# A change to a kernel

A Trainium2 kernel in Tile for eight cores. Each change is traced through the code before it is run; then its result is given, and at the end why.

## The inputs

From the reference program:

~~~python
kernel_name = 'mk_seq_preln_d1_jaxref_r8_dd3721'
_drawn_inputs = setup_float32
def setup_float32(seed: int=0):
    np.random.seed(seed)
    _w = jnp.asarray
    def _L0_attn_setup():
        import jax, jax.numpy as jnp
        import numpy as np
        B, L, D_IN, D_OUT, H, WIN = (1, 256, 128, 128, 16, 64)
        D_H = D_OUT // H
        key = jax.random.key(0)
        ks = jax.random.split(key, 5)
        s = 0.02
        return {'x': jax.random.normal(ks[0], (B, L, D_IN), dtype=jnp.float32), 'Wq': jax.random.normal(ks[1], (D_IN, D_OUT), dtype=jnp.float32) * s, 'Wk': jax.random.normal(ks[2], (D_IN, D_OUT), dtype=jnp.float32) * s, 'Wv': jax.random.normal(ks[3], (D_IN, D_OUT), dtype=jnp.float32) * s, 'Wo': jax.random.normal(ks[4], (D_OUT, D_IN), dtype=jnp.float32) * s}
    _L0_attn_in = _L0_attn_setup()
    def _L0_ffn_setup():
        import jax, jax.numpy as jnp
        import numpy as np
        TOP_K = 2
        CAPACITY_FACTOR = 1.0
        key = jax.random.key(0)
        ks = jax.random.split(key, 4)
        sl, bs, hs, ffn, E = (256, 8, 128, 512, 8)
        x = jax.random.normal(ks[0], (sl, bs, hs), dtype=jnp.float32)
        w_router = jax.random.normal(ks[1], (hs, E), dtype=jnp.float32) * 0.02
        w1 = jax.random.normal(ks[2], (E, hs, ffn), dtype=jnp.float32) * 0.02
        w2 = jax.random.normal(ks[3], (E, ffn, hs), dtype=jnp.float32) * 0.02
        bias = jnp.zeros((1, 1, hs), dtype=jnp.float32)
        return {'x': x, 'w_router': w_router, 'w1': w1, 'w2': w2, 'bias': bias}
    _L0_ffn_in = _L0_ffn_setup()
    _d = {'L0_attn_x': _L0_attn_in['x'], 'L0_attn_Wq': _L0_attn_in['Wq'], 'L0_attn_Wk': _L0_attn_in['Wk'], 'L0_attn_Wv': _L0_attn_in['Wv'], 'L0_attn_Wo': _L0_attn_in['Wo'], 'L0_ffn_w_router': _L0_ffn_in['w_router'], 'L0_ffn_w1': _L0_ffn_in['w1'], 'L0_ffn_w2': _L0_ffn_in['w2'], 'L0_ffn_bias': _L0_ffn_in['bias']}
    _x0 = _d['L0_attn_x']
    _d['L0_attn_x'] = jax.random.normal(jax.random.fold_in(jax.random.key(0), 1), (8, 1024, 128), dtype=_x0.dtype)
    del _x0
    return _d
def setup_float32(seed=0):
    import zlib
    import numpy as np
    out = dict(_drawn_inputs(seed))
    spreads = {'L0_ffn_bias': (0.0, 0.1)}
    factors = {'L0_attn_Wq': 8.0,
     'L0_attn_Wk': 8.0,
     'L0_attn_Wv': 8.0,
     'L0_attn_Wo': 7.971,
     'L0_ffn_w_router': 5.303,
     'L0_ffn_w1': 4.756,
     'L0_ffn_w2': 4.689}
    for name, (base, spread) in spreads.items():
        noise = np.random.default_rng([zlib.crc32(name.encode()), seed]).standard_normal(out[name].shape)
        drawn = base * np.exp(spread * noise) if base else spread * noise
        out[name] = jnp.asarray(drawn.astype(out[name].dtype))
    for name, factor in factors.items():
        out[name] = (out[name] * factor).astype(out[name].dtype)
    return out
def setup_inputs():
    return {k: jnp.asarray(v).astype(jnp.bfloat16) for k, v in setup_float32(0).items()}
~~~

## The kernel

This version passes the check below. Parts that the changes do not touch are left out, as marked.

~~~python
import ml_dtypes
import numpy as np
import concourse.bass as bass
from concourse import mybir
F32 = mybir.dt.float32
BF16 = mybir.dt.bfloat16
F16 = mybir.dt.float16
ALU = mybir.AluOpType
AF = mybir.ActivationFunctionType
AX = mybir.AxisListType
CORES = ("core_a", "core_b", "hbm")
SSCALE = 2.0**-16
def input_shard_spec():
    return {"L0_attn_x": (CORES, None, None)}
def _consts():
    p = np.arange(128)
    s = p // 32
    i = p % 32
    ident = np.eye(128)
    selT = (i[:, None] == i[None, :]).astype(np.float32)
    c = np.arange(96)
    age = c[None, :] - i[:, None]
    tri = np.where((age >= 0) & (age < 64), 0.0, -30000.0)
    tri4 = np.tile(tri, (1, 4))
    hm = np.repeat(((p // 8) % 4)[:, None] == np.arange(4)[None, :], 32, axis=1)
    vm = np.repeat(s[:, None] == np.arange(4)[None, :], 8, axis=1)
    ca = np.concatenate([ident, selT, tri4, hm, vm], 1).astype(np.float16)
    iota = np.tile((1000 + np.arange(128))[None, :], (128, 1))
    lstrict = (p[:, None] < p[None, :]).astype(np.float32)
    cb = np.concatenate([lstrict, iota], 1).astype(np.float16)
    tb = np.tile(-1e-6 * np.arange(8), (128, 2))
    cf = tb.astype(np.float32)
    sones = (((np.arange(32) // 8)[None, :] == s[:, None]) * SSCALE).astype(ml_dtypes.bfloat16)
    lt = np.repeat((np.arange(8)[None, :] < np.arange(8)[:, None]), 8, axis=1)
    j = np.arange(192)
    ok = (j[None, :] > p[:, None]) & (j[None, :] <= p[:, None] + 64)
    fm = np.where(np.stack([ok & (j[None, :] >= 64), ok] + [ok] * 6), 0.0, -1.0)
    fm = fm.reshape(4, 2, 128, 192).transpose(0, 2, 1, 3).reshape(4, 128, 384)
    return ca, cb, cf, sones, lt.astype(np.float32), fm.astype(np.float32)
def kernel(tc, ins, outs):
    nc = tc.nc
    x, out = ins["L0_attn_x"], outs[0]
    pid = nc.sync.partition_id()
    ca_d, cb_d, cf_d, so_d, lt_d, fm_d = [nc.inline_tensor(a, name=f"cst{k}") for k, a in enumerate(_consts())]
    Q = range(4)
    ET = mybir.EngineType
    with (
        tc.tile_pool(name="w", bufs=1) as wp,
        tc.tile_pool(name="act", bufs=1) as ap,
        tc.tile_pool(name="tmp", bufs=2) as tp,
        tc.tile_pool(name="psb", bufs=2, space=bass.MemoryType.PSUM) as pb,
        tc.tile_pool(name="psa", bufs=2, space=bass.MemoryType.PSUM) as pa,
        tc.tile_pool(name="pss", bufs=2, space=bass.MemoryType.PSUM) as pss,
    ):
        big = lambda: pb.tile([128, 2, 512], F32, name="big")
        accb = lambda: pa.tile([128, 512], F32, name="accb")
        sm = lambda: pss.tile([128, 512], F32, name="sm")
        sm16 = lambda: pss.tile([128, 1024], F16, name="sm16", tag="sm")
        xv = x[0].rearrange("(q p c) d -> p q c d", q=4, c=2)
        xsa = ap.tile([128, 4, 2, 128], BF16, name="xs")
        xs = [xsa[:, q] for q in Q]
        ca = wp.tile([128, 800], F16, name="ca")
        cf = wp.tile([128, 16], F32, name="cf")
        cb = wp.tile([128, 256], F16, name="cb")
        sones = wp.tile([128, 32], BF16, name="sones")
        wqkv = [wp.tile([128, 128], BF16, name=f"wqkv{k}") for k in range(4)]
        wr = wp.tile([128, 8], BF16, name="wr")
        bias = wp.tile([128, 128], BF16, name="bias")
        lt = wp.tile([128, 64], F32, name="lt")
        w1 = wp.tile([128, 8, 512], BF16, name="w1")
        w2 = wp.tile([128, 8, 4, 128], BF16, name="w2")
        nc.sync.dma_start(out=xs[0], in_=xv[:, 0])
        nc.scalar.dma_start(out=ca[:, 0:128], in_=ca_d[:, 0:128])
        nc.sync.dma_start(out=xs[1], in_=xv[:, 1])
        nc.scalar.dma_start(out=wqkv[0][:], in_=ins["L0_attn_Wq"][:, :])
        nc.sync.dma_start(out=wqkv[1][:], in_=ins["L0_attn_Wk"][:, :])
        nc.scalar.preload_act_table_set("natural_log_exp_and_others")
        nc.sync.dma_start(out=wqkv[2][:], in_=ins["L0_attn_Wv"][:, :])
        nc.sync.dma_start(out=ca[:, 128:800], in_=ca_d[:, 128:800])
        nc.sync.dma_start(out=xs[2], in_=xv[:, 2])
        nc.sync.dma_start(out=xs[3], in_=xv[:, 3])
        nc.sync.dma_start(out=sones[:], in_=so_d[:, :])
        nc.sync.dma_start(out=wqkv[3][:], in_=ins["L0_attn_Wo"][:, :])
        nc.sync.dma_start(out=wr[:], in_=ins["L0_ffn_w_router"][:, :])
        nc.sync.dma_start(out=cf[:], in_=cf_d[:, :])
        nc.sync.dma_start(out=cb[:], in_=cb_d[:, :])
        nc.sync.dma_start(out=bias[:], in_=ins["L0_ffn_bias"][0].broadcast_to([128, 128]))
        nc.sync.dma_start(out=lt[:], in_=lt_d[bass.ds(pid, 1), :].broadcast_to([128, 64]))
        for e2 in range(2):
            es = slice(4 * e2, 4 * e2 + 4)
            nc.sync.dma_start(out=w1[:, es], in_=ins["L0_ffn_w1"][es].rearrange("e h f -> h e f"))
        for e2 in range(2):
            es = slice(4 * e2, 4 * e2 + 4)
            nc.sync.dma_start(out=w2[:, es], in_=ins["L0_ffn_w2"][es].rearrange("e (f c) h -> f e c h", c=4))
        ident, selT, tri4 = ca[:, 0:128], ca[:, 128:256], ca[:, 256:640]
        hm = ca[:, 640:768].rearrange("p (s i) -> p s i", s=4)
        vm = ca[:, 768:800].rearrange("p (s d) -> p s d", s=4)
        lstrict, iota = cb[:, 0:128], [cb[:, 128:192], cb[:, 192:256]]
        ones = wp.tile([128, 128], F16, name="ones")
        mhalf = wp.tile([128, 2], F32, name="mhalf")
        nc.gpsimd.memset(mhalf[:], -0.5)
        eps = wp.tile([128, 1], F32, name="eps")
        nc.vector.memset(eps[:], 1e-5)
        nc.vector.memset(ones[:], 1.0)
        def bn(src):
            st = tp.tile([128, 2, 6], F32, name="st", bufs=4)
            mv = tp.tile([128, 2, 2], F32, name="mv", bufs=8)
            for c in range(2):
                nc.vector.bn_stats(out=st[:, c], in_=src[:, c])
            for c in range(2):
                nc.vector.bn_aggr(out=mv[:, c], in_=st[:, c])
            return mv
        def rstd_act(mv):
            r = tp.tile([128, 2], F32, name="rstd", bufs=8)
            nc.scalar.activation(r[:], mv[:, :, 1], AF.Ln, bias=eps[:])
            nc.scalar.activation(r[:], r[:], AF.Exp, scale=-0.5)
            return r
        def rstd_pool(mv):
            r = tp.tile([128, 2], F32, name="rstd", bufs=8)
            nc.gpsimd.tensor_scalar(out=r[:], in0=mv[:, :, 1], scalar1=1e-5, scalar2=None, op0=ALU.add)
            nc.gpsimd.tensor_tensor(out=r[:], in0=r[:], in1=mhalf[:], op=ALU.pow)
            return r
        def normalize(src, dst, mv, r):
            for c in range(2):
                nc.vector.tensor_scalar(
                    out=dst[:, c], in0=src[:, c], scalar1=mv[:, c, 0:1], scalar2=r[:, c : c + 1],
                    op0=ALU.subtract, op1=ALU.mult,
                )
        qT = [ap.tile([128, 320], F16, name=f"qT{q}") for q in Q]
        kx = [ap.tile([128, 8, 4, 32], F16, name=f"kx{q}") for q in Q]
        vx = [ap.tile([128, 8, 4, 4, 8], F16, name=f"vx{q}") for q in Q]
        kT = [ap.tile([128, 256], F16, name=f"kT{q}") for q in Q]
        vc = [ap.tile([128, 8, 4, 8], F16, name=f"vc{q}") for q in Q]
        xnT = [ap.tile([128, 256], F16, name=f"xnT{q}") for q in Q]
        nc.gpsimd.memset(qT[3][:, 256:320], 0.0)
        S = {}
        zr = wp.tile([128, 512], F16, name="zr")
# ... lines 138 to 141 left out
        def h_bn(q):
            S["mv", q] = bn(xs[q])
        def h_rs(q):
            S["r", q] = rstd_act(S["mv", q])
        def h_norm(q):
            xn = tp.tile([128, 2, 128], F16, name="xn", bufs=3)
            normalize(xs[q], xn, S["mv", q], S["r", q])
            S["xn", q] = xn
        def h_T(q):
            ps = sm16()
            for c in range(2):
                nc.tensor.transpose(ps[:, c * 128 : (c + 1) * 128], S["xn", q][:, c], ident)
            S["hps", q] = ps
        def h_xt(q):
            nc.vector.tensor_copy(
                out=xnT[q][:].rearrange("p (t c) -> p c t", c=2),
                in_=S["hps", q][:, 0:256].rearrange("p (c t) -> p c t", c=2),
            )
        def h_qk(q):
            ps = sm()
            S["qk", q] = ps
            nc.tensor.matmul(ps[:, 0:256], wqkv[0][:], xnT[q][:], start=True, stop=True)
            nc.tensor.matmul(ps[:, 256:512], wqkv[1][:], xnT[q][:], start=True, stop=True)
        def h_cp(q):
            ps = S["qk", q]
            nc.scalar.copy(kT[q][:], ps[:, 256:512])
            nc.scalar.copy(qT[q][:, 0:256], ps[:, 0:256])
            if q:
                nc.gpsimd.tensor_copy(out=qT[q - 1][:, 256:320], in_=qT[q][:, 0:64])
        def h_kx(q, lo=0, n=8):
            sh = [128, n, 4, 32]
            nc.vector.tensor_tensor(
                out=kx[q][:, lo : lo + n],
                in0=kT[q][:].rearrange("p (b i) -> p b i", i=32)[:, lo : lo + n].unsqueeze(2).broadcast_to(sh),
                in1=hm.unsqueeze(1).broadcast_to(sh), op=ALU.mult,
            )
        def h_v(q):
            ps = sm()
            for b in range(8):
                for s in range(4):
                    nc.tensor.matmul(
                        ps[32 * s : 32 * s + 32, 32 * b : 32 * b + 32], xnT[q][:, 32 * b : 32 * b + 32],
                        wqkv[2][:].rearrange("p (g s d) -> p g s d", g=4, s=4)[:, :, s], start=True, stop=True,
                    )
            S["v", q] = ps
        def h_vc(q, dve=False):
            ps = S["v", q]
            if dve:
                nc.vector.tensor_copy(out=vc[q][:].rearrange("p b g d -> p (b g d)"), in_=ps[:, 0:256])
            else:
                nc.scalar.copy(vc[q][:].rearrange("p b g d -> p (b g d)"), ps[:, 0:256])
        def h_vx(q):
            sh = [128, 32, 4, 8]
            nc.vector.tensor_tensor(
                out=vx[q][:].rearrange("p b g s d -> p (b g) s d"),
                in0=vc[q][:].rearrange("p b g d -> p (b g) d").unsqueeze(2).broadcast_to(sh),
                in1=vm.unsqueeze(1).broadcast_to(sh), op=ALU.mult,
            )
# ... lines 200 to 203 left out
        def sc(G, gp):
            q, u = divmod(G, 2)
            ps = big()
            S["sc", G, gp] = ps
            for gg in range(2):
                r = quads[2 * gp + gg]
                nc.tensor.matmul(
                    ps[:, gg, 0:384].rearrange("p (j k c) -> p j k c", j=4, k=3)[:, :, 0:3:2],
                    selT[r], tri2[r], start=True, stop=False, skip_group_check=True,
                )
            for j in range(4):
                b = 4 * u + j
                for gg in range(2):
                    r = quads[2 * gp + gg]
                    nc.tensor.matmul(
                        ps[:, gg, j * 96 : (j + 1) * 96], kx[q][r, b].rearrange("p s i -> p (s i)"),
                        qT[q][r, b * 32 : b * 32 + 96], start=False, stop=True, skip_group_check=True,
                    )
        def ex_(G, gp):
            P = tp.tile([128, 2, 384], BF16, name="P", bufs=6)
            nc.scalar.activation(P[:], S["sc", G, gp][:, :, 0:384], AF.Exp, scale=8.0**-0.5)
            S["P", G, gp] = P
        def pv(G):
            q, u = divmod(G, 2)
            Ps = [S["P", G, 0], S["P", G, 1]]
            if G == 0:
                acc[0] = accb()
            if u == 1 and q < 3:
                acc[q + 1] = accb()
            for j in range(4):
                b = 4 * u + j
                gb = 8 * q + b
                for qq in (q, q + 1):
                    lo, hi = max(32 * gb, 256 * qq), min(32 * gb + 96, 256 * qq + 256)
                    if lo >= hi or qq > 3:
                        continue
                    for k in range(2):
                        for g in range(4):
                            lhsT = vx[q][:, b, g].rearrange("p s d -> p (s d)") if k == 0 else sones[:]
                            oo = k * 256 - 256 * qq
                            nc.tensor.matmul(
                                acc[qq][quads[g], lo + oo : hi + oo], lhsT,
                                Ps[g // 2][:, g % 2, j * 96 + lo - 32 * gb : j * 96 + hi - 32 * gb],
                                start=(first[qq] < 4), stop=False, skip_group_check=True,
                            )
                            first[qq] += 1
        def warm(q, n):
            for k in range(n):
                nc.tensor.matmul(acc[q][:], zr[:, 0:128], zr[:], start=False, stop=False, skip_group_check=True)
        x2a = ap.tile([128, 4, 2, 128], F32, name="x2")
        xfa = ap.tile([128, 4, 2, 128], F16, name="xf")
        qva = ap.tile([128, 64, 2], F16, name="qv")
        x2, xf = [x2a[:, q] for q in Q], [xfa[:, q] for q in Q]
        sel = ap.tile([128, 4, 2, 8], F16, name="sel")
        lg = ap.tile([128, 4, 2, 8], F32, name="lg")
        m8 = ap.tile([128, 4, 2, 8], F32, name="m8")
        OHa = ap.tile([128, 4, 2, 8, 64], F16, name="OH")
        OH = [OHa[:, q] for q in Q]
        def p_ls(q):
            ls = tp.tile([128, 256], F32, name="ls", bufs=3)
            S["ls", q] = ls
            nc.scalar.activation(ls[:], acc[q][:, 256:512], AF.Ln)
            nc.scalar.activation(ls[:], ls[:], AF.Exp, scale=-1.0)
        def p_ctx(q):
            ls = S["ls", q]
            ctx = ap.tile([128, 256], F16, name=f"ctx{q}")
            nc.vector.scalar_tensor_tensor(
                out=ctx[:], in0=acc[q][:, 0:256], scalar=SSCALE, in1=ls[:], op0=ALU.mult, op1=ALU.mult
            )
            S["ctx", q] = ctx
        okr = ap.tile([128, 4, 256], F16, name="okr")
        bad = ap.tile([128, 1], mybir.dt.int32, name="bad")
        def p_chk(q):
            pr = tp.tile([128, 256], F32, name="pr")
            nc.vector.scalar_tensor_tensor(
                out=pr[:], in0=S["ls", q][:], scalar=2.0**60, in1=acc[q][:, 256:512], op0=ALU.min, op1=ALU.mult
            )
            nc.gpsimd.tensor_scalar(out=pr[:], in0=pr[:], scalar1=1.0, scalar2=None, op0=ALU.subtract)
            nc.gpsimd.tensor_tensor(out=pr[:], in0=pr[:], in1=pr[:], op=ALU.mult)
            nc.gpsimd.tensor_scalar(out=okr[:, q], in0=pr[:], scalar1=0.0025, scalar2=None, op0=ALU.is_le)
        def r_ok():
            ps = sm()
            for q in Q:
                nc.tensor.matmul(ps[:, 0:256], ones[:], okr[:, q], start=(q == 0), stop=(q == 3))
            nc.vector.tensor_reduce(out=bad[:], in_=ps[:, 0:256], axis=AX.X, op=ALU.min)
        def r_bad(redo):
            rv = nc.values_load(bad[0:1, 0:1], min_val=0, max_val=10000)
            with tc.If(rv < 5120):
                t1 = lambda n, shape, dt=F16: tp.tile([128, *shape], dt, name="bd" + n, bufs=1)
                B = big()
                qa, ka, na = t1("qa", [1024]), t1("ka", [1088]), t1("na", [1088])
                qq, kq, nq = t1("qq", [256]), t1("kq", [320]), t1("nq", [320])
                km, fm, v = t1("km", [4, 320]), t1("fm", [2, 192], F32), t1("v", [2, 128])
                sc_, mx, E = t1("sc", [4, 192], F32), t1("mx", [4], F32), t1("E", [4, 192])
                su, PT, cx, cT = t1("su", [4], F32), t1("PT", [2, 512]), t1("cx", [128]), t1("cT", [256])
                xsq, x2q, xfq, xfT = t1("xs", [2, 128]), t1("x2", [2, 128], F32), t1("xf", [2, 128]), t1("xT", [256])
                st, mv, r = t1("st", [2, 6], F32), t1("mv", [2, 2], F32), t1("r", [2], F32)
                lgq, mq, sq, qq2 = t1("lg", [16], F32), t1("m8", [16], F32), t1("se", [16]), t1("q2", [16, 2])
                tr = B[:, 1].bitcast(F16)
                with tc.For_i(0, 1):
                    nc.vector.memset(ka[:, 0:64], 0.0)
                    nc.vector.memset(na[:, 0:64], 0.0)
                    for q in Q:
                        nc.vector.tensor_copy(out=qa[:, 256 * q : 256 * q + 256], in_=qT[q][:, 0:256])
                        nc.vector.tensor_copy(out=ka[:, 256 * q + 64 : 256 * q + 320], in_=kT[q][:])
                        nc.vector.tensor_copy(out=na[:, 256 * q + 64 : 256 * q + 320], in_=xnT[q][:])
                with tc.For_i(0, 4) as q:
                    nc.sync.dma_start(out=fm[:].rearrange("p c j -> p (c j)"), in_=fm_d[bass.ds(q, 1)].rearrange("a p j -> (a p) j"))
                    nc.vector.tensor_copy(out=qq[:], in_=qa[:, bass.ds(q * 256, 256)])
                    nc.vector.tensor_copy(out=kq[:], in_=ka[:, bass.ds(q * 256, 320)])
                    nc.vector.tensor_copy(out=nq[:], in_=na[:, bass.ds(q * 256, 320)])
                    nc.vector.tensor_copy(out=xsq[:], in_=xsa[:, bass.ds(q, 1)].rearrange("p a c d -> p (a c) d"))
                    nc.vector.tensor_tensor(
                        out=km[:], in0=kq[:].unsqueeze(1).broadcast_to([128, 4, 320]),
                        in1=hm[:, :, 0:1].broadcast_to([128, 4, 320]), op=ALU.mult,
                    )
                    for c in range(2):
                        k0 = 128 * c
                        nc.tensor.matmul(B[:, 0, 0:128], nq[:, k0 : k0 + 128], wqkv[2][:], start=True, stop=True)
                        nc.tensor.matmul(B[0:64, 1, 0:128], nq[:, k0 + 128 : k0 + 192], wqkv[2][:], start=True, stop=True)
                        nc.vector.tensor_copy(out=v[:, 0], in_=B[:, 0, 0:128])
                        nc.vector.tensor_copy(out=v[0:64, 1], in_=B[0:64, 1, 0:128])
                        for g in range(4):
                            gs = slice(32 * g, 32 * g + 32)
                            for a in range(2):
                                nc.tensor.matmul(
                                    B[:, a, 0:384].rearrange("p (s j) -> p s j", s=2), qq[gs, k0 : k0 + 128],
                                    km[gs, 2 * a : 2 * a + 2, k0 : k0 + 192], start=True, stop=True,
                                )
                            for a in range(2):
                                nc.vector.scalar_tensor_tensor(
                                    out=sc_[:, 2 * a : 2 * a + 2], in0=fm[:, c].unsqueeze(1).broadcast_to([128, 2, 192]),
                                    scalar=1e30, in1=B[:, a, 0:384].rearrange("p (s j) -> p s j", s=2),
                                    op0=ALU.mult, op1=ALU.add,
                                )
                            nc.vector.tensor_reduce(out=mx[:], in_=sc_[:], axis=AX.X, op=ALU.max)
                            nc.vector.tensor_tensor(
                                out=sc_[:], in0=sc_[:], in1=mx[:].unsqueeze(2).broadcast_to([128, 4, 192]),
                                op=ALU.subtract,
                            )
                            nc.scalar.activation(sc_[:], sc_[:], AF.Exp, scale=8.0**-0.5)
                            nc.vector.tensor_reduce(out=su[:], in_=sc_[:], axis=AX.X, op=ALU.add)
                            nc.vector.reciprocal(out=su[:], in_=su[:])
                            nc.vector.tensor_tensor(
                                out=E[:], in0=sc_[:], in1=su[:].unsqueeze(2).broadcast_to([128, 4, 192]), op=ALU.mult
                            )
                            for s in range(4):
                                nc.tensor.transpose(tr[:, 128 * s : 128 * s + 128], E[:, s, 0:128], ident)
                                nc.tensor.transpose(tr[0:64, 512 + 128 * s : 640 + 128 * s], E[:, s, 128:192], ident)
                            nc.vector.tensor_copy(out=PT[:, 0], in_=tr[:, 0:512])
                            nc.vector.tensor_copy(out=PT[0:64, 1], in_=tr[0:64, 512:1024])
                            for s in range(4):
                                hs = slice(32 * g + 8 * s, 32 * g + 8 * s + 8)
                                ss = slice(128 * s, 128 * s + 128)
                                nc.tensor.matmul(
                                    B[:, 0, 8 * s : 8 * s + 8], PT[:, 0, ss], v[:, 0, hs], start=True, stop=False
                                )
                                nc.tensor.matmul(
                                    B[:, 0, 8 * s : 8 * s + 8], PT[0:64, 1, ss], v[0:64, 1, hs], start=False, stop=True
                                )
                            nc.vector.tensor_copy(out=cx[:, 32 * g : 32 * g + 32], in_=B[:, 0, 0:32])
                        nc.tensor.transpose(tr[:, 0:128], cx[:], ident)
                        nc.vector.tensor_copy(out=cT[:, k0 : k0 + 128], in_=tr[:, 0:128])
                    for c in range(2):
                        nc.tensor.matmul(
                            B[:, 0, c * 128 : c * 128 + 128], cT[:].rearrange("p (t c) -> p c t", c=2)[:, c], wqkv[3][:],
                            start=True, stop=True,
                        )
                    nc.vector.tensor_tensor(
                        out=x2q[:], in0=B[:, 0, 0:256].rearrange("p (c d) -> p c d", c=2), in1=xsq[:], op=ALU.add
                    )
                    for c in range(2):
# ... lines 376 to 378 left out
                    nc.scalar.activation(r[:], mv[:, :, 1], AF.Ln, bias=eps[:])
                    nc.scalar.activation(r[:], r[:], AF.Exp, scale=-0.5)
                    normalize(x2q, xfq, mv, r)
                    nc.vector.tensor_copy(out=xfa[:, bass.ds(q, 1)].rearrange("p a c d -> p (a c) d"), in_=xfq[:])
                    nc.vector.tensor_tensor(
                        out=x2a[:, bass.ds(q, 1)].rearrange("p a c d -> p (a c) d"), in0=x2q[:],
                        in1=bias[:].unsqueeze(1).broadcast_to([128, 2, 128]), op=ALU.add,
                    )
                    for c in range(2):
                        nc.tensor.transpose(tr[:, 128 * c : 128 * c + 128], xfq[:, c], ident)
                    nc.vector.tensor_copy(out=xfT[:], in_=tr[:, 0:256])
                    for c in range(2):
                        nc.tensor.matmul(
# ... lines 392 to 420 left out
        def p_wo(q):
            ps = sm()
            S["pps", q] = ps
            for c in range(2):
                nc.tensor.matmul(
                    ps[:, c * 128 : c * 128 + 128], S["ctx", q][:].rearrange("p (t c) -> p c t", c=2)[:, c], wqkv[3][:],
                    start=True, stop=True,
                )
        def p_res(q):
            ps = S["pps", q]
            nc.vector.tensor_tensor(
                out=x2[q], in0=ps[:, 0:256].rearrange("p (c d) -> p c d", c=2), in1=xs[q], op=ALU.add
            )
            S["mv2", q] = bn(x2[q])
            S["r2", q] = rstd_pool(S["mv2", q])
        def p_norm(q):
            normalize(x2[q], xf[q], S["mv2", q], S["r2", q])
            nc.gpsimd.tensor_tensor(
                out=x2[q], in0=x2[q], in1=bias[:].unsqueeze(1).broadcast_to([128, 2, 128]), op=ALU.add
            )
        def p_T(q):
            xt_ps = S["pps", q][:, 256:384].bitcast(F16)
            for c in range(2):
                nc.tensor.transpose(xt_ps[:, c * 128 : (c + 1) * 128], xf[q][:, c], ident)
        def p_xf(q):
            ps = S["pps", q]
            xfT = tp.tile([128, 256], F16, name="xfT")
            S["xfT", q] = xfT
            nc.vector.tensor_copy(out=xfT[:], in_=ps[:, 256:384].bitcast(F16))
        def p_lg(q):
            ps = S["pps", q]
            xfT = S["xfT", q]
            for c in range(2):
                nc.tensor.matmul(
                    ps[:, 384 + c * 8 : 392 + c * 8], xfT[:, c * 128 : (c + 1) * 128], wr[:], start=True, stop=True
                )
        def p_rt(q):
            ps = S["pps", q]
            nc.vector.tensor_tensor(
                out=lg[:, q], in0=ps[:, 384:400].rearrange("p (c e) -> p c e", c=2),
                in1=cf[:].rearrange("p (c e) -> p c e", c=2), op=ALU.add,
            )
            for c in range(2):
                nc.vector.max(out=m8[:, q, c], in_=lg[:, q, c])
            nc.vector.tensor_tensor(
                out=sel[:, q], in0=lg[:, q], in1=m8[:, q, :, 1:2].broadcast_to([128, 2, 8]), op=ALU.is_ge
            )
        def p_rk(q):
            ps = S["pps", q]
            nc.tensor.matmul(
                ps[:, 448:464], lstrict, sel[:, q].rearrange("p c e -> p (c e)"), start=True, stop=True
            )
        def p_qv(q):
            ps = S["pps", q]
            qv = qva[:, 16 * q : 16 * q + 16]
            nc.vector.scalar_tensor_tensor(
                out=qv, in0=sel[:, q].rearrange("p c e -> p (c e)").unsqueeze(2).broadcast_to([128, 16, 2]), scalar=1000.0, in1=ps[:, 448:464].unsqueeze(2).broadcast_to([128, 16, 2]),
                op0=ALU.mult, op1=ALU.add,
            )
        def p_oh(q, eng=None):
            qv = qva[:, 16 * q : 16 * q + 16]
            (eng or nc.vector).tensor_tensor(
                out=OH[q].rearrange("p c e (j k) -> p (c e) j k", k=2), in0=qv.unsqueeze(2).broadcast_to([128, 16, 32, 2]),
                in1=iota[0].rearrange("p (j k) -> p j k", k=2).unsqueeze(1).broadcast_to([128, 16, 32, 2]), op=ALU.is_equal,
            )
        W16 = ap.tile([128, 64, 2], F16, name="W16")
        ct = ap.tile([128, 8], F32, name="ct")
        ovf = ap.tile([128, 5], mybir.dt.int32, name="ovf")
        cts = ap.tile([128, 8, 8], F32, name="cts")
        rks = ap.tile([128, 64], F32, name="rks")
        ex = ap.tile([128, 8, 8], F32, name="rex")
        def r_cnt():
            cps = sm()
            S["cps"] = cps
            nc.tensor.matmul(cps[:, 0:64], ones[:], sel[:].rearrange("p q c e -> p (q c e)"), start=True, stop=True)
        def r_send(cc, recv):
            cps = S["cps"]
            nc.vector.tensor_reduce(
                out=ct[:], in_=cps[:, 0:64].rearrange("p (a e) -> p e a", e=8), axis=AX.X, op=ALU.add
            )
            S["inc"] = cc.remote_dma_broadcast_einops(cts[:], ct[:], remote_sem=recv, repeat="R p f -> S p R f")
        def r_flag():
            nc.vector.tensor_reduce(
                out=ovf[:, 0:4], in_=S["cps"][:, 0:64].rearrange("p (q a) -> p q a", q=4), axis=AX.X, op=ALU.max
            )
            nc.vector.tensor_reduce(out=ovf[:, 4:5], in_=S["cps"][:, 0:64], axis=AX.X, op=ALU.max)
        def r_over():
            rv = nc.values_load(ovf[0:1, 4:5], min_val=0, max_val=128)
            with tc.If(rv > 64):
                op = lambda n, *shape: tp.tile([128, *shape], F16, name="ov" + n, bufs=1)
                B = big()
                oh, ow, xg, wt = op("h", 2, 8, 64), op("w", 2, 8, 64), op("x", 8, 2, 64), op("t", 8, 128)
                h = tp.tile([128, 8, 4, 128], BF16, name="ovg", bufs=1)
# ... lines 514 to 582 left out
        def r_soft():
            l3 = lg[:].rearrange("p q c e -> p (q c) e")
            m3 = m8[:].rearrange("p q c e -> p (q c) e")
            d = tp.tile([128, 8, 8], F32, name="rd")
            nc.vector.tensor_tensor(out=d[:], in0=l3, in1=m3[:, :, 0:1].broadcast_to([128, 8, 8]), op=ALU.subtract)
            t = tp.tile([128, 8, 8], F32, name="rt")
# ... lines 589 to 592 left out
            se = tp.tile([128, 8], F32, name="se")
# ... lines 594 to 598 left out
        def r_valid(cc, recv):
            cc.wait_inc(recv, S["inc"], acquire=[cts[:]])
            cm = tp.tile([128, 8, 8], F32, name="cm")
            nc.vector.tensor_tensor(out=cm[:], in0=cts[:], in1=lt[:].rearrange("p (a b) -> p a b", a=8), op=ALU.mult)
            base = tp.tile([128, 8], F32, name="base")
            nc.vector.tensor_reduce(out=base[:], in_=cm[:].rearrange("p r e -> p e r"), axis=AX.X, op=ALU.add)
            rk = tp.tile([128, 8, 8], F32, name="rk")
# ... lines 606 to 613 left out
        mine = [ap.tile([128, 256], BF16, name=f"mine{q}") for q in Q]
        every = [ap.tile([128, 8, 256], BF16, name=f"every{q}") for q in Q]
        def f_gather(q, ps=None):
            if ps is None:
                S["xg", q] = tp.tile([128, 8, 2, 64], F16, name="xg")
                ps = big()
            S["gps", q] = ps
            for c in range(2):
                nc.tensor.matmul(
                    ps[:, c], xf[q][:, c], OH[q][:, c].rearrange("p e j -> p (e j)"), start=True, stop=True
                )
        def f_xg(q, ps=None):
            ps, xg = S["gps", q], S["xg", q]
            nc.scalar.copy(xg[:].rearrange("p e c j -> p c e j"), ps[:].rearrange("p c (e j) -> p c e j", e=8))
        def f_up(q, e2, ps=None):
            if ps is None:
                ps = big()
                S["h", q, e2] = tp.tile([128, 2, 4, 128], BF16, name="hT", bufs=12)
            for ee in range(2):
                e = 2 * e2 + ee
                for f in range(4):
                    nc.tensor.matmul(
                        ps[:, ee, f * 128 : f * 128 + 128], w1[:, e].rearrange("p (f c) -> p c f", c=4)[:, f],
                        S["xg", q][:, e].rearrange("p c j -> p (c j)"), start=True, stop=True,
                    )
            h = S["h", q, e2]
            nc.scalar.activation(h[:].rearrange("p a f s -> p a (f s)"), ps[:], AF.Gelu_apprx_tanh)
        def f_ow(q):
            ow = tp.tile([128, 2, 8, 64], F16, name="ow")
            S["ow", q] = ow
            nc.vector.tensor_tensor(
                out=ow[:].rearrange("p c e (j k) -> p (c e) j k", k=2),
                in0=OH[q].rearrange("p c e (j k) -> p (c e) j k", k=2),
                in1=W16[:, 16 * q : 16 * q + 16].unsqueeze(2).broadcast_to([128, 16, 32, 2]), op=ALU.mult,
            )
        def f_oht(q):
            tps = sm16()
            S["tps", q] = tps
            for e in range(8):
                for c in range(2):
                    nc.tensor.transpose(
                        tps[64 * c : 64 * c + 64, 128 * e : 128 * e + 128], S["ow", q][:, c, e], ident
                    )
        def f_ohc(q):
            OHT = tp.tile([128, 8, 128], F16, name="OHT")
            nc.vector.tensor_copy(out=OHT[:].rearrange("p e t -> p (e t)"), in_=S["tps", q][:])
            S["OHT", q] = OHT
        def f_down(q, e2, ps=None):
            if e2 % 2 == 0 and ps is None:
                S["y", q, e2 // 2] = accb()
            yv = S["y", q, e2 // 2][:].rearrange("p (e d) -> p e d", e=4)
            for ee in range(2):
                e = 2 * e2 + ee
                for f in range(4):
                    nc.tensor.matmul(
                        yv[:, e % 4], S["h", q, e2][:, ee, f], w2[:, e, f], start=(f == 0), stop=(f == 3)
                    )
        def f_ys(q, e4):
            if e4 == 0:
                S["ys", q] = tp.tile([128, 8, 128], F16, name="ys", bufs=3)
            nc.vector.tensor_copy(
                out=S["ys", q][:, 4 * e4 : 4 * e4 + 4], in_=S["y", q, e4][:].rearrange("p (e d) -> p e d", e=4)
            )
        def f_comb(q):
            ops = big()
            S["ops", q] = ops
            for e in range(8):
                for c in range(2):
                    nc.tensor.matmul(
                        ops[:, c, 0:128], S["OHT", q][64 * c : 64 * c + 64, e], S["ys", q][64 * c : 64 * c + 64, e],
                        start=(e == 0), stop=(e == 7),
                    )
        def f_out(q):
            ops = S["ops", q]
            nc.vector.tensor_tensor(
                out=mine[q][:].rearrange("p (c d) -> p c d", c=2), in0=ops[:, :, 0:128], in1=x2[q], op=ALU.add
            )
        def ship(q, cc, sem):
            inc = cc.remote_dma_broadcast_einops(every[q][:], mine[q][:], remote_sem=sem, repeat="R p f -> S p R f")
            cc.wait_inc(sem, inc, acquire=[every[q][:]])
            nc.sync.dma_start(
                out=out[:, 256 * q : 256 * q + 256, :].rearrange("r (p c) d -> p r (c d)", c=2), in_=every[q][:]
            )
        with tc.collective(
            replica_groups=[list(range(8))], shared_outs=[cts[:]] + [e[:] for e in every], sems=5
        ) as cc, tc.manual_schedule(engines={ET.PE, ET.Activation, ET.DVE}):
# ... lines 700 to 754 left out
            h_cp(3)
            h_vc(2, True)
            ex_(3, 0)
            ex_(3, 1)
# ... lines 759 to 761 left out
            h_v(3)
            h_vc(3, True)
            sc(4, 0)
            p_ls(0)
            p_ctx(0)
            p_chk(0)
# ... lines 768 to 778 left out
            p_chk(1)
# ... lines 780 to 785 left out
            p_T(0)
# ... lines 787 to 797 left out
            p_qv(0)
# ... lines 799 to 803 left out
            p_chk(2)
# ... lines 805 to 820 left out
            p_ctx(3)
            p_chk(3)
# ... lines 823 to 836 left out
            p_T(3)
# ... lines 838 to 840 left out
            p_lg(3)
# ... lines 842 to 844 left out
            r_ok()
# ... lines 846 to 921 left out
~~~

## The check

Each version is built for the chip and then run in the instruction-level simulator with its race detector on. The run must end, and the outputs must be finite and agree with the reference within bounds. A version can fail by a data race, a semaphore race, a deadlock, NaN or inf, wrong values, a read of memory that it has not written, or a refusal by the build. The simulator fills memory that was never written with NaN and refuses most reads of bytes that still belong to an earlier tile. Tile gives a tile its slot at its first write; tiles of one tag take their slots in the order in which the code first writes them, while other ready work may be reordered; a deadlock over slots is found when the kernel is built.

## Change 1, to the kernel above

~~~diff
--- before.py
+++ after.py
@@ -24,7 +24,8 @@
     tri4 = np.tile(tri, (1, 4))
     hm = np.repeat(((p // 8) % 4)[:, None] == np.arange(4)[None, :], 32, axis=1)
     vm = np.repeat(s[:, None] == np.arange(4)[None, :], 8, axis=1)
-    ca = np.concatenate([ident, selT, tri4, hm, vm], 1).astype(np.float16)
+    hmx = (p // 8)[:, None] == np.arange(16)[None, :]
+    ca = np.concatenate([ident, selT, tri4, hm, vm, hmx], 1).astype(np.float16)
     iota = np.tile((1000 + np.arange(128))[None, :], (128, 1))
     lstrict = (p[:, None] < p[None, :]).astype(np.float32)
     cb = np.concatenate([lstrict, iota], 1).astype(np.float16)
@@ -35,7 +36,6 @@
     j = np.arange(192)
     ok = (j[None, :] > p[:, None]) & (j[None, :] <= p[:, None] + 64)
     fm = np.where(np.stack([ok & (j[None, :] >= 64), ok] + [ok] * 6), 0.0, -1.0)
-    fm = fm.reshape(4, 2, 128, 192).transpose(0, 2, 1, 3).reshape(4, 128, 384)
     return ca, cb, cf, sones, lt.astype(np.float32), fm.astype(np.float32)
 def kernel(tc, ins, outs):
     nc = tc.nc
@@ -59,7 +59,7 @@
         xv = x[0].rearrange("(q p c) d -> p q c d", q=4, c=2)
         xsa = ap.tile([128, 4, 2, 128], BF16, name="xs")
         xs = [xsa[:, q] for q in Q]
-        ca = wp.tile([128, 800], F16, name="ca")
+        ca = wp.tile([128, 816], F16, name="ca")
         cf = wp.tile([128, 16], F32, name="cf")
         cb = wp.tile([128, 256], F16, name="cb")
         sones = wp.tile([128, 32], BF16, name="sones")
@@ -76,7 +76,7 @@
         nc.sync.dma_start(out=wqkv[1][:], in_=ins["L0_attn_Wk"][:, :])
         nc.scalar.preload_act_table_set("natural_log_exp_and_others")
         nc.sync.dma_start(out=wqkv[2][:], in_=ins["L0_attn_Wv"][:, :])
-        nc.sync.dma_start(out=ca[:, 128:800], in_=ca_d[:, 128:800])
+        nc.sync.dma_start(out=ca[:, 128:816], in_=ca_d[:, 128:816])
         nc.sync.dma_start(out=xs[2], in_=xv[:, 2])
         nc.sync.dma_start(out=xs[3], in_=xv[:, 3])
         nc.sync.dma_start(out=sones[:], in_=so_d[:, :])
@@ -94,6 +94,7 @@
             nc.sync.dma_start(out=w2[:, es], in_=ins["L0_ffn_w2"][es].rearrange("e (f c) h -> f e c h", c=4))
         ident, selT, tri4 = ca[:, 0:128], ca[:, 128:256], ca[:, 256:640]
         hm = ca[:, 640:768].rearrange("p (s i) -> p s i", s=4)
+        hmx = ca[:, 800:816]
         vm = ca[:, 768:800].rearrange("p (s d) -> p s d", s=4)
         lstrict, iota = cb[:, 0:128], [cb[:, 128:192], cb[:, 192:256]]
         ones = wp.tile([128, 128], F16, name="ones")
@@ -292,10 +293,11 @@
                 t1 = lambda n, shape, dt=F16: tp.tile([128, *shape], dt, name="bd" + n, bufs=1)
                 B = big()
                 qa, ka, na = t1("qa", [1024]), t1("ka", [1088]), t1("na", [1088])
-                qq, kq, nq = t1("qq", [256]), t1("kq", [320]), t1("nq", [320])
-                km, fm, v = t1("km", [4, 320]), t1("fm", [2, 192], F32), t1("v", [2, 128])
+                qq, kq, nq = t1("qq", [128]), t1("kq", [192]), t1("nq", [192])
+                km, fm, v, v4 = t1("km", [4, 192]), t1("fm", [192], F32), t1("v", [2, 128]), t1("v4", [2, 32])
                 sc_, mx, E = t1("sc", [4, 192], F32), t1("mx", [4], F32), t1("E", [4, 192])
-                su, PT, cx, cT = t1("su", [4], F32), t1("PT", [2, 512]), t1("cx", [128]), t1("cT", [256])
+                su, PT, cx = t1("su", [4], F32), t1("PT", [2, 512]), t1("cx", [128])
+                cA, cT, hg = t1("cA", [1024]), t1("cT", [256]), t1("hg", [4])
                 xsq, x2q, xfq, xfT = t1("xs", [2, 128]), t1("x2", [2, 128], F32), t1("xf", [2, 128]), t1("xT", [256])
                 st, mv, r = t1("st", [2, 6], F32), t1("mv", [2, 2], F32), t1("r", [2], F32)
                 lgq, mq, sq, qq2 = t1("lg", [16], F32), t1("m8", [16], F32), t1("se", [16]), t1("q2", [16, 2])
@@ -307,63 +309,59 @@
                         nc.vector.tensor_copy(out=qa[:, 256 * q : 256 * q + 256], in_=qT[q][:, 0:256])
                         nc.vector.tensor_copy(out=ka[:, 256 * q + 64 : 256 * q + 320], in_=kT[q][:])
                         nc.vector.tensor_copy(out=na[:, 256 * q + 64 : 256 * q + 320], in_=xnT[q][:])
+                with tc.For_i(0, 8) as j:
+                    nc.sync.dma_start(out=fm[:], in_=fm_d[bass.ds(j, 1)].rearrange("a p j -> (a p) j"))
+                    nc.vector.tensor_copy(out=qq[:], in_=qa[:, bass.ds(j * 128, 128)])
+                    nc.vector.tensor_copy(out=kq[:], in_=ka[:, bass.ds(j * 128, 192)])
+                    nc.vector.tensor_copy(out=nq[:], in_=na[:, bass.ds(j * 128, 192)])
+                    nc.tensor.matmul(B[:, 0, 0:128], nq[:, 0:128], wqkv[2][:], start=True, stop=True)
+                    nc.tensor.matmul(B[0:64, 1, 0:128], nq[:, 128:192], wqkv[2][:], start=True, stop=True)
+                    nc.vector.tensor_copy(out=v[:, 0], in_=B[:, 0, 0:128])
+                    nc.vector.tensor_copy(out=v[0:64, 1], in_=B[0:64, 1, 0:128])
+                    with tc.For_i(0, 4) as g:
+                        nc.vector.tensor_copy(out=hg[:], in_=hmx[:, bass.ds(g * 4, 4)])
+                        nc.vector.tensor_copy(out=v4[:, 0], in_=v[:, 0, bass.ds(g * 32, 32)])
+                        nc.vector.tensor_copy(out=v4[0:64, 1], in_=v[0:64, 1, bass.ds(g * 32, 32)])
+                        nc.vector.tensor_tensor(
+                            out=km[:], in0=kq[:].unsqueeze(1).broadcast_to([128, 4, 192]),
+                            in1=hg[:].unsqueeze(2).broadcast_to([128, 4, 192]), op=ALU.mult,
+                        )
+                        for a in range(2):
+                            nc.tensor.matmul(
+                                B[:, a, 0:384].rearrange("p (s j) -> p s j", s=2), qq[:], km[:, 2 * a : 2 * a + 2],
+                                start=True, stop=True,
+                            )
+                        for a in range(2):
+                            nc.vector.scalar_tensor_tensor(
+                                out=sc_[:, 2 * a : 2 * a + 2], in0=fm[:].unsqueeze(1).broadcast_to([128, 2, 192]),
+                                scalar=1e30, in1=B[:, a, 0:384].rearrange("p (s j) -> p s j", s=2),
+                                op0=ALU.mult, op1=ALU.add,
+                            )
+                        nc.vector.tensor_reduce(out=mx[:], in_=sc_[:], axis=AX.X, op=ALU.max)
+                        nc.vector.tensor_tensor(
+                            out=sc_[:], in0=sc_[:], in1=mx[:].unsqueeze(2).broadcast_to([128, 4, 192]), op=ALU.subtract
+                        )
+                        nc.scalar.activation(sc_[:], sc_[:], AF.Exp, scale=8.0**-0.5)
+                        nc.vector.tensor_reduce(out=su[:], in_=sc_[:], axis=AX.X, op=ALU.add)
+                        nc.vector.reciprocal(out=su[:], in_=su[:])
+                        nc.vector.tensor_tensor(
+                            out=E[:], in0=sc_[:], in1=su[:].unsqueeze(2).broadcast_to([128, 4, 192]), op=ALU.mult
+                        )
+                        for s in range(4):
+                            nc.tensor.transpose(tr[:, 128 * s : 128 * s + 128], E[:, s, 0:128], ident)
+                            nc.tensor.transpose(tr[0:64, 512 + 128 * s : 640 + 128 * s], E[:, s, 128:192], ident)
+                        nc.vector.tensor_copy(out=PT[:, 0], in_=tr[:, 0:512])
+                        nc.vector.tensor_copy(out=PT[0:64, 1], in_=tr[0:64, 512:1024])
+                        for s in range(4):
+                            hs, ss = slice(8 * s, 8 * s + 8), slice(128 * s, 128 * s + 128)
+                            nc.tensor.matmul(B[:, 0, hs], PT[:, 0, ss], v4[:, 0, hs], start=True, stop=False)
+                            nc.tensor.matmul(B[:, 0, hs], PT[0:64, 1, ss], v4[0:64, 1, hs], start=False, stop=True)
+                        nc.vector.tensor_copy(out=cx[:, bass.ds(g * 32, 32)], in_=B[:, 0, 0:32])
+                    nc.tensor.transpose(tr[:, 0:128], cx[:], ident)
+                    nc.vector.tensor_copy(out=cA[:, bass.ds(j * 128, 128)], in_=tr[:, 0:128])
                 with tc.For_i(0, 4) as q:
-                    nc.sync.dma_start(out=fm[:].rearrange("p c j -> p (c j)"), in_=fm_d[bass.ds(q, 1)].rearrange("a p j -> (a p) j"))
-                    nc.vector.tensor_copy(out=qq[:], in_=qa[:, bass.ds(q * 256, 256)])
-                    nc.vector.tensor_copy(out=kq[:], in_=ka[:, bass.ds(q * 256, 320)])
-                    nc.vector.tensor_copy(out=nq[:], in_=na[:, bass.ds(q * 256, 320)])
+                    nc.vector.tensor_copy(out=cT[:], in_=cA[:, bass.ds(q * 256, 256)])
                     nc.vector.tensor_copy(out=xsq[:], in_=xsa[:, bass.ds(q, 1)].rearrange("p a c d -> p (a c) d"))
-                    nc.vector.tensor_tensor(
-                        out=km[:], in0=kq[:].unsqueeze(1).broadcast_to([128, 4, 320]),
-                        in1=hm[:, :, 0:1].broadcast_to([128, 4, 320]), op=ALU.mult,
-                    )
-                    for c in range(2):
-                        k0 = 128 * c
-                        nc.tensor.matmul(B[:, 0, 0:128], nq[:, k0 : k0 + 128], wqkv[2][:], start=True, stop=True)
-                        nc.tensor.matmul(B[0:64, 1, 0:128], nq[:, k0 + 128 : k0 + 192], wqkv[2][:], start=True, stop=True)
-                        nc.vector.tensor_copy(out=v[:, 0], in_=B[:, 0, 0:128])
-                        nc.vector.tensor_copy(out=v[0:64, 1], in_=B[0:64, 1, 0:128])
-                        for g in range(4):
-                            gs = slice(32 * g, 32 * g + 32)
-                            for a in range(2):
-                                nc.tensor.matmul(
-                                    B[:, a, 0:384].rearrange("p (s j) -> p s j", s=2), qq[gs, k0 : k0 + 128],
-                                    km[gs, 2 * a : 2 * a + 2, k0 : k0 + 192], start=True, stop=True,
-                                )
-                            for a in range(2):
-                                nc.vector.scalar_tensor_tensor(
-                                    out=sc_[:, 2 * a : 2 * a + 2], in0=fm[:, c].unsqueeze(1).broadcast_to([128, 2, 192]),
-                                    scalar=1e30, in1=B[:, a, 0:384].rearrange("p (s j) -> p s j", s=2),
-                                    op0=ALU.mult, op1=ALU.add,
-                                )
-                            nc.vector.tensor_reduce(out=mx[:], in_=sc_[:], axis=AX.X, op=ALU.max)
-                            nc.vector.tensor_tensor(
-                                out=sc_[:], in0=sc_[:], in1=mx[:].unsqueeze(2).broadcast_to([128, 4, 192]),
-                                op=ALU.subtract,
-                            )
-                            nc.scalar.activation(sc_[:], sc_[:], AF.Exp, scale=8.0**-0.5)
-                            nc.vector.tensor_reduce(out=su[:], in_=sc_[:], axis=AX.X, op=ALU.add)
-                            nc.vector.reciprocal(out=su[:], in_=su[:])
-                            nc.vector.tensor_tensor(
-                                out=E[:], in0=sc_[:], in1=su[:].unsqueeze(2).broadcast_to([128, 4, 192]), op=ALU.mult
-                            )
-                            for s in range(4):
-                                nc.tensor.transpose(tr[:, 128 * s : 128 * s + 128], E[:, s, 0:128], ident)
-                                nc.tensor.transpose(tr[0:64, 512 + 128 * s : 640 + 128 * s], E[:, s, 128:192], ident)
-                            nc.vector.tensor_copy(out=PT[:, 0], in_=tr[:, 0:512])
-                            nc.vector.tensor_copy(out=PT[0:64, 1], in_=tr[0:64, 512:1024])
-                            for s in range(4):
-                                hs = slice(32 * g + 8 * s, 32 * g + 8 * s + 8)
-                                ss = slice(128 * s, 128 * s + 128)
-                                nc.tensor.matmul(
-                                    B[:, 0, 8 * s : 8 * s + 8], PT[:, 0, ss], v[:, 0, hs], start=True, stop=False
-                                )
-                                nc.tensor.matmul(
-                                    B[:, 0, 8 * s : 8 * s + 8], PT[0:64, 1, ss], v[0:64, 1, hs], start=False, stop=True
-                                )
-                            nc.vector.tensor_copy(out=cx[:, 32 * g : 32 * g + 32], in_=B[:, 0, 0:32])
-                        nc.tensor.transpose(tr[:, 0:128], cx[:], ident)
-                        nc.vector.tensor_copy(out=cT[:, k0 : k0 + 128], in_=tr[:, 0:128])
                     for c in range(2):
                         nc.tensor.matmul(
                             B[:, 0, c * 128 : c * 128 + 128], cT[:].rearrange("p (t c) -> p c t", c=2)[:, c], wqkv[3][:],
@@ -764,7 +762,6 @@
             sc(4, 0)
             p_ls(0)
             p_ctx(0)
-            p_chk(0)
             ex_(4, 0)
             sc(4, 1)
             ex_(4, 1)
@@ -776,13 +773,13 @@
             warm(2, 1)
             p_ls(1)
             p_ctx(1)
-            p_chk(1)
             ex_(5, 0)
             sc(5, 1)
             ex_(5, 1)
             pv(4)
             p_wo(1)
             p_norm(0)
+            p_chk(0)
             p_T(0)
             p_xf(0)
             p_res(1)
@@ -795,13 +792,13 @@
             pv(5)
             p_rk(0)
             p_norm(1)
+            p_chk(1)
             p_qv(0)
             sc(7, 0)
             p_T(1)
             p_ls(2)
             p_oh(0)
             p_ctx(2)
-            p_chk(2)
             ex_(7, 0)
             sc(7, 1)
             ex_(7, 1)
@@ -818,8 +815,8 @@
             p_ls(3)
             nc.scalar.preload_act_table_set("gelu_apprx_tanh_and_others")
             p_norm(2)
+            p_chk(2)
             p_ctx(3)
-            p_chk(3)
             p_qv(1)
             f_up(0, 0)
             p_T(2)
@@ -834,15 +831,16 @@
             f_xg(1)
             f_up(0, 1)
             p_norm(3)
+            p_chk(3)
             p_T(3)
             p_qv(2)
             f_down(0, 0)
             p_xf(3)
+            r_ok()
             p_lg(3)
             f_up(0, 2)
             p_rt(3)
             f_down(0, 1)
-            r_ok()
             r_bad([(f_gather, 0), (f_xg, 0), (f_up, 0, 0), (f_gather, 1), (f_xg, 1), (f_up, 0, 1), (f_down, 0, 0), (f_up, 0, 2), (f_down, 0, 1)])
             r_cnt()
             p_rk(3)
~~~

### Trace

1. The diff, in order.
- `_consts`: `hmx` [128,16] is appended to `ca`; `fm` stays [8,128,192].
- `ca` widens from 800 to 816 columns, with its DMA `ca[:, 128:816]`; `hmx = ca[:, 800:816]`.
- `r_bad`: `qq`, `kq`, `nq`, `km` and `fm` shrink; `v4`, `cA` and `hg` are new. The loop over q is split into j in 0..7 with g in 0..3 inside, then q in 0..3. It uses both halves of `B`.
- Schedule: `p_chk(0)` to `p_chk(3)` move later, each behind `p_norm` of the same q. They touch `acc[q]` (tag accb, two slots), `ls` (three slots), `pr` (two slots) and `okr`.
- `r_ok()` moves ahead of `p_lg(3)`. It touches an `sm` slot, `okr` and `bad`.

2. Constants. Widths are 128+128+384+128+32 = 800, and 16 more give 816, which matches the tile and the two DMAs 0:128 and 128:816. `hmx[p, k]` is 1 where p//8 == k. For g = 0, columns 0..3 mark partitions 0..31; for g = 3, columns 12..15 mark partitions 96..127. Every byte is written before `hg` copies it.

3. `fm`. Block j of `fm_d` is [1,128,192], rearranged to [128,192], the tile's shape. Block 0 carries the extra `j >= 64` test for the zero padding in `ka`, and blocks 1..7 carry `ok`. The old form packed blocks 2q and 2q+1 per q, so j = 2q+c names the same block.

4. The rewritten attention. At j = 0, `qq` is columns 0..127 and `kq` 0..191; at j = 3, `qq` starts at 384 and `kq` spans 384..575; at j = 7, `kq` ends at 896+192 = 1088, the width of `ka`. Old offsets were 256q+128c, the same numbers. The score matmul now contracts all 128 partitions, but `km` is zero outside the head's 8 rows, so the sums match. `v4` holds columns 32g..32g+31 and only rows 0:64 of its second half are read, the rows that are written. `cx` gets 32 columns on each of four trips before its transpose; `cA` gets 128 on each of eight before `cT` reads 256 at q*256.

5. Are the new operands legal and ordered? `E`, `PT`, `v4` and `ident` are F16, score and value matmuls write F32 `B`, and transposes write the F16 view `tr`. Scores in `B[:, 1]` are read into `sc_` before `tr` overwrites that bank; these are accesses to one tile, which Tile orders. `cA` adds 2048 bytes, while `qq`, `kq`, `nq`, `km` and `fm` give back 256+256+256+1024+768 = 2560. `v4` and `hg` add 136 and `ca` adds 32, so space does not grow. The unseen remainder of `r_bad` is not judged.

6. `p_chk(0)` and its slot. The lines are `nc.vector.scalar_tensor_tensor(` with `in0=S["ls", q][:]` and `in1=acc[q][:, 256:512]`. So this is a DVE read of accumulator q in PSUM. `ls` has three buffers, and `p_ls(3)` comes after the new place of `p_chk(0)`, so `ls` gives no trouble. Pool `psa` has `bufs=2` and `accb` is one tag: `acc[0]` takes slot 0, `acc[1]` slot 1, `acc[2]` slot 0 again, `acc[3]` slot 1. Question: where does `acc[2]` get its first write, relative to this read?

7. The first write of `acc[2]`. `if u == 1 and q < 3: acc[q + 1] = accb()` makes it in `pv(3)` (q=1, u=1). There b = 4..7 and gb = 12..15.
- gb = 12: lo = 384, hi = 480 for qq = 1; qq = 2 has lo = 512 > 480 and is skipped.
- gb = 13: hi is 512; qq = 2 has lo = 512 and is skipped.
- gb = 14: qq = 1 covers 448..512; qq = 2 covers 512..544 and is the first write of `acc[2]`.
- gb = 15: qq = 1 covers 480..512, so `acc[1]` is still being written after `acc[2]` has been started.
The call of `pv(3)` is in left-out lines, but its place is bounded: the printed `warm(2, 1)` writes `acc[2][:]`, which exists only after `pv(3)`, and that call stands before `p_ls(1)` and `p_ctx(1)`.

8. The waits. A tile's slot is released only after all its accessors, `p_chk(0)` now included. So PE at gb = 14, qq = 2 waits for DVE to finish `p_chk(0)`. The scope is `tc.manual_schedule(engines={ET.PE, ET.Activation, ET.DVE})`, so these engines keep written order. In the new order DVE has `p_ctx(1)`, later `p_norm(0)`, then `p_chk(0)`. `p_ctx(1)` reads `acc[1][:, 0:256]`, and also `ls` for q = 1, which ACT makes from `acc[1][:, 256:512]`. Both need the gb = 15 writes, which stand behind the blocked gb = 14 write on PE. The ring is: PE gb = 14 waits for `p_chk(0)`; `p_chk(0)` stands behind `p_ctx(1)` on DVE; `p_ctx(1)` waits for PE gb = 15.

9. Could something open the ring? The old place of `p_chk(0)`, straight after `p_ctx(0)`, came before `p_ctx(1)` on DVE, and both needed only `acc[0]`, complete after `pv(2)`'s part (gb up to 7, all in `pv(1)`). A correction to that aside: gb = 7 is in `pv(1)`, so `acc[0]` is complete after `pv(1)`. There was no ring then. Now no third slot exists, and under this `manual_schedule` a matmul on PE cannot pass another written before it. DVE, listed too, keeps its written order. The ring stays closed.

10. The others, briefly. `p_chk(1)` now follows `pv(5)`, whose gb = 22 first writes `acc[3]` in slot 1. DVE work before it, `p_norm(1)`, needs `p_wo(1)`, which stands ahead of `pv(5)`, and `p_ctx(2)` is after it; lines between are partly left out. `p_chk(2)` and `p_chk(3)` precede `f_down(0, 0)` and the later y tile, which reuse slots 0 and 1. `r_ok` reads `okr` for all four q after `p_chk(3)` is issued, and its `sm` slot follows `p_qv(2)`, the printed last reader of `S["pps", 2]`.

11. Weighing. The rewritten fallback holds up in the printed lines. The moved `p_chk(0)` keeps `acc[0]` alive past the first write of `acc[2]`, while DVE must first pass `p_ctx(1)`, which needs the rest of the same `pv(3)`. That holds on every schedule with those engine orders, so it is a slot deadlock, met when the kernel is built.

Verdict before the run: it deadlocks (chance of passing: 4 in 100).

### Result

The version deadlocked.

~~~text
concourse.bass_interp.DeadlockException: Deadlock detected!
Tile accb_700 (needed by I-725, InstMatmult from kernel.py::245) is waiting for a slot of tag 'accb' (without tag= or offset=, a tile's tag is its name) of pool 'psa' (bufs=2); all of that tag's slots are held by accb_412, accb_484.
If the tiles on a line above must be live at the same time, raise bufs= for their tag or give some of them another tag.
Core 0, ins I-726, InstMatmult from kernel.py::245 deadlocked waiting for instruction I-725, InstMatmult from kernel.py::245 to start in instruction I-726
Core 0, ins I-727, InstMatmult from kernel.py::245 deadlocked waiting for instruction I-726, InstMatmult from kernel.py::245 to start in instruction I-727
Core 0, ins I-729, InstMatmult from kernel.py::245 deadlocked waiting for instruction I-727, InstMatmult from kernels/tile_own_a
~~~

## Trying a fix

Step 8 found this ring: I-725 is core 0's blocked gb = 14 matmul, accb_700 is `acc[2]`, and accb_412 and accb_484 are `acc[0]` and `acc[1]`. `p_chk(0)` must precede `p_ctx(1)`. `p_chk(1)` likewise outlasts `acc[3]`'s first write, so it moves ahead of `pv(5)`.

~~~diff
--- before.py
+++ after.py
@@ -763,4 +763,5 @@
             p_ls(0)
             p_ctx(0)
+            p_chk(0)
             ex_(4, 0)
             sc(4, 1)
@@ -780,8 +781,8 @@
             p_wo(1)
             p_norm(0)
-            p_chk(0)
             p_T(0)
             p_xf(0)
             p_res(1)
+            p_chk(1)
             sc(6, 0)
             p_lg(0)
@@ -793,5 +794,4 @@
             p_rk(0)
             p_norm(1)
-            p_chk(1)
             p_qv(0)
             sc(7, 0)
~~~

The last reads of `acc[0]` and `acc[1]` now stand before `pv(3)` and `pv(5)` write the next tenants, so neither waits on work behind it. `pr` keeps two slots and `ls` three, and no space is added. `p_chk(2)` and `p_chk(3)` still precede `f_down(0, 0)`, and `r_ok` follows `p_qv(2)`. The remaining risk is a hidden fault in the rewritten `r_bad`, whose left-out remainder is unseen; a pass is likely. Chance of passing: 85 in 100.

The patched version passed the check.

The run confirms that the patch cures the fault; the patched version was not run on a chip. It keeps the rewrite, the early `r_ok()` and the late `p_chk(2)` and `p_chk(3)`. `p_chk(0)` goes back to its old place, while `p_chk(1)` gives up its place behind `p_norm(1)` but still stands later than in the kernel above. That `p_chk(1)` outlasts the first write of `acc[3]` does not by itself close a ring, and no run tested that hunk alone, so its need is not proven. "now stand before `pv(3)`" guesses at left-out lines; the printed ones show only `p_chk(0)` ahead of `p_ctx(1)`.

## Why change 1 failed

The rule comes from the section on the check: a tile takes its slot at its first write, and pool `psa` has `bufs=2`, so `acc[2]` needs the last read of `acc[0]` to be done. Before the change `p_chk(0)` stood right after `p_ctx(0)`, ahead of `p_ctx(1)` on DVE, and its DVE read needed nothing that PE issues after that first write.

On a chip. The build stops while the instructions are being ordered, so no program exists and nothing reaches a chip.

The trace in hindsight. The forecast was right. Steps 7 and 8 decided it and hold on recount.

One slip was mended on the spot: step 9 said "complete after `pv(2)`'s part" and then corrected it to `pv(1)`, which is the true place (gb 4 to 7).

The exact place of `pv(3)` lies in left-out lines, but the printed `warm(2, 1)` bounds it. The passing run met no fault in the `r_bad` rewrite, which the patched version keeps. Step 10's `acc[3]` question stays open for the failing version, because the patched version also moves `p_chk(1)`.

To carry over. When an access to a rotating tile is moved later under a fixed engine order, find the first write of the tile that takes its slot, and check that neither the moved access nor anything ahead of it on its engine needs, directly or through other engines, that write or work behind it on the writing engine.
